# A change to a kernel

A Trainium2 kernel in raw Bass. Each change is traced through the code before it is run; then its result is given, and at the end why.

## The inputs

The reference program's inputs, by name, type and shape:

~~~text
x: float32 [2, 32, 512]
ctx_4096: float32 [2, 512, 512]
mask_1x1xSxS2_ff0: float32 [1, 1, 32, 512]
L0_xattn_x1_scale: float32 [1]
L0_xattn_x1_zp: float32 [1]
L0_xattn_x2_scale: float32 [1]
L0_xattn_x2_zp: float32 [1]
L0_attn_w_q: float32 [512, 512]
L0_attn_w_k: float32 [512, 512]
L0_attn_w_v: float32 [512, 512]
L0_attn_w_o: float32 [512, 512]
L0_ffn_router_w: float32 [512, 16]
L0_ffn_router_b: float32 [16]
L0_ffn_router_bias: float32 [16]
L0_ffn_ew1: float32 [16, 512, 128]
L0_ffn_eb1: float32 [16, 128]
L0_ffn_ew2: float32 [16, 512, 128]
L0_ffn_eb2: float32 [16, 128]
L0_ffn_ew3: float32 [16, 128, 512]
L0_ffn_eb3: float32 [16, 512]
L0_ffn_sw1: float32 [512, 256]
L0_ffn_sb1: float32 [256]
L0_ffn_sw2: float32 [512, 256]
L0_ffn_sb2: float32 [256]
L0_ffn_sw3: float32 [256, 512]
L0_ffn_sb3: float32 [512]
L1_xattn_Wq: float32 [4096, 512]
L1_xattn_Wk: float32 [1024, 512]
L1_xattn_Wv: float32 [1024, 512]
L1_xattn_Wo: float32 [512, 4096]
L1_xattn_q_norm_w: float32 [128]
L1_xattn_k_norm_w: float32 [128]
L1_attn_Wq: float32 [512, 512]
L1_attn_bq: float32 [512]
L1_attn_Wk: float32 [512, 512]
L1_attn_bk: float32 [512]
L1_attn_Wv: float32 [512, 512]
L1_attn_bv: float32 [512]
L1_attn_Wo: float32 [512, 512]
L1_attn_bo: float32 [512]
L1_ffn_W: float32 [512, 512]
L1_ffn_b: float32 [512]
L1_ffn_A: float32 [64, 512]
L1_ffn_B: float32 [512, 64]
L1_ffn_gate_w: float32 [4, 512]
L1_ffn_gate_b: float32 [4]
~~~

## The kernel

This version passes the check below. Parts that the changes do not touch are left out, as marked.

~~~python
from contextlib import ExitStack
import numpy as np
import concourse.bass as bass
from concourse import mybir
F32 = mybir.dt.float32
F32R = mybir.dt.float32r
BF16 = mybir.dt.bfloat16
ALU = mybir.AluOpType
ACT = mybir.ActivationFunctionType
AX_X = mybir.AxisListType.X
P = 128
B, S, D = 2, 32, 512
T = B * S
CTX = 512
KC = D // P
NH, DK = 32, 16
HPC = P // DK
E, INTER, GROUPS = 16, 128, 4
H, KVH, HD = 32, 8, 128
GH = H // KVH
LN_EPS = 1e-5
BIG = 1e30
RANKS = (8, 16, 32, 64)
THRESH4 = 4 * float(np.float32(0.001))
# ... lines 25 to 27 left out
C_QW, C_KW, C_RB, C_RBIAS, C_GB, C_Q = 408, 409, 410, 426, 442, 446
C_N = 450
FB_EB, FB_SB, FB_SB3, FB_N = 0, 2048, 2304, 2816
L_AG, L_BT, L_ROWS, L_QKB, L_N = 0, 272, 784, 2320, 2832
SLOT = 2048
# ... lines 33 to 37 left out
UNITS, TILES = 32, 8
KUNITS = 16
FILL_TO = {}
_n = 0
for _name, _k in FILL:
    FILL_TO[_name] = (_n, _n + _k)
# ... lines 44 to 50 stand in the diff
var_ready rstd_ready xn_ready xnT_psum xT_ready
xq_ready xqT_psum xqT_ready ctx_aff q2_ready mix_done x_new
kbd_ready qT_sb vbd_zero vbd_ready s_done s_shift e_done pt_ready o_done ot_ready
router_done lg_ready re_done gate_ready gateT_psum gateT_ready
silu_in silu_done h_ready hT_psum hT_ready
# ... lines 56 to 63 stand in the diff
    with ExitStack() as ctx:
        def sb(name, shape, dt=F32):
            return ctx.enter_context(nc.sbuf_tensor(name, shape, dt))
        s = {name: ctx.enter_context(nc.semaphore(name)) for name in SEMS}
        ring = sb("ring", [P, SLOTS, SLOT])
        with nc.sbuf_tensor("cts", [P, 2, B, SLOT], F32R) as cts, nc.sbuf_tensor("wsp", [P, 2, 2, SLOT], F32R) as wsp:
            pass
        lastw = sb("lastw", [P, 8, SLOT])
        kT = sb("kT", [P, KVH, B, CTX])
        V = sb("V", [P, 2, TILES, 512])
        r1 = sb("r1", [P, FB_N])
        r2 = sb("r2", [P, 3072])
        x = sb("x", [T, D])
        xn = sb("xn", [T, D])
        xT = sb("xT", [P, KC, T])
        cst = sb("cst", [P, C_N])
        ksq = sb("ksq", [P, 512])
        kn = sb("kn", [P, 3, 512])
        nmask = kn[:, 2, :]
        sc = sb("sc", [P, 260])
        ps = ctx.enter_context(nc.psum_tensor("ps", [P, 8, 512], F32))
        ctxn = V[:, 0]
        q2 = ring[:, SLOTS - 1, :].bitcast(BF16).rearrange("p (g n) -> p g n", n=512)
        vraw = V[:, 1].rearrange("p t n -> p (t n)")
        kraw = kT[:, 4:8].rearrange("p g b n -> p (g b n)")
        hi_lo = {("c", b): (cts[:, 0, b, :], cts[:, 1, b, :]) for b in range(B)}
# ... lines 90 to 98 stand in the diff
        prob, probT = r1[:, 0:512], r1[:, 512:1024]
        qTs = r1[:, 1024:1280].rearrange("p (c t) -> p c t", c=KC)
        ots = r1[:, 1280:1536].rearrange("p (c t) -> p c t", c=KC)
        kbd = r2[:, 0:2048].rearrange("p (b c h k) -> p b c h k", b=B, c=KC, h=HPC)
        vbd = r2[:, 2048:3072].rearrange("p (g e) -> p g e", e=64)
        xq, xqT = r1[0:T, 0:256].bitcast(BF16), r1[:, 256:384].bitcast(BF16).rearrange("p (k t) -> p k t", k=KC)
        onesb = r1[:, 384:400].bitcast(BF16)
        mixt = r1[0:T, 512:1024]
        fb = r1
        fa, fs, fh = r2[:, 0:512], r2[:, 512:1024], r2[:, 1024:1536]
        fhT = [r2[:, 1536 + 512 * i:2048 + 512 * i].rearrange("p (j h t) -> p j h t", j=4, h=2) for i in range(2)]
        fhTs = r2[:, 2560:2688].rearrange("p (h t) -> p h t", h=2)
        fss = r2[:, 2688:2816]
        fhs = r2[:, 2816:2944]
        gateT = r2[0:E, 2944:3008]
        qTx = r1[:, 0:2048].rearrange("p (g b n) -> p g b n", b=B, n=P)
        qsq, qn = r2[:, 0:512], [r2[:, 512:1024], r2[:, 1024:1536]]
        pb = [r2[:, 512 * i:512 * i + 512] for i in range(3)]
        ptb = [r2[:, 1536 + 512 * i:2048 + 512 * i] for i in range(2)]
# ... lines 118 to 123 stand in the diff
        of = lastw[:, 5, 0:256].rearrange("p (i t) -> p i t", i=4)
        xm, xmT = lastw[0:T, 5, 256:320], lastw[0:T, 5, 320:384]
        ident = cst[:, C_ID:C_ID + P]
        hmask = cst[:, C_HM:C_HM + HPC]
        st6, mv = sc[0:T, 0:6], sc[0:T, 6:8]
        ve, rstd = sc[0:T, 8:9], sc[0:T, 9:10]
# ... lines 130 to 135 stand in the diff
        kss = [sc[:, 72 + 4 * i:76 + 4 * i] for i in range(2)]
        kms = [sc[:, 80 + 4 * i:84 + 4 * i] for i in range(2)]
        rk = [sc[:, 88 + 4 * i:92 + 4 * i] for i in range(2)]
        lg, re, score, gate = sc[:, 96:112], sc[:, 112:128], sc[:, 128:144], sc[:, 144:160]
        gsel = sc[:, 160:168]
        gm, g4, pen4, rz = sc[:, 168:172], sc[:, 172:176], sc[:, 176:180], sc[:, 180:184]
        ms = sc[:, 184:200]
        pmx, psm, prc = sc[:, 200:216], sc[:, 216:232], sc[:, 232:248]
        ge, gsc = sc[0:T, 248:252], sc[0:T, 252:256]
        rw_t = sb("rw_t", [P, 64])
        pairs = r2[:, 0:256].rearrange("p (i j) -> p i j", j=16)
        pairs2 = r2[:, 256:512].rearrange("p (i j) -> p i j", j=16)
        def bank(n):
            return ps[:, n, :]
        def halves(n, lo=0, w=256):
            return [ps[T * h:T * h + T, n, lo:lo + w] for h in range(2)]
        def slot(i):
            return ring[:, i % SLOTS, :]
        def turned(n):
            return n // 4 - 3 if n % 4 == 1 and 0 <= n // 4 - 3 < KUNITS else None
        def ended(n0, n1):
# ... lines 157 to 169 stand in the diff
            def load_item(i):
                if i >= SLOTS:
                    sp.wait_ge(s["item_used"], i - SLOTS + 1)
                if i == SLOTS - 1:
                    sp.wait_ge(s["mix_done"], 1)
                sp.dma_start(slot(i), items_d[i]).then_inc(s[f"slot{i % SLOTS}"], 16)
# ... lines 176 to 190 stand in the diff
            sp.dma_start(rw_t[:, :], rw_d).then_inc(s["rw_in"], 16)
# ... lines 192 to 202 stand in the diff
            for g in range(4):
                sp.dma_start(nmask[S * g:S * g + S, :], mask_d).then_inc(s["mask_in"], 16)
            sp.wait_ge(s["kv_unit_done"], UNITS)
            for i in range(5):
                sp.dma_start(lastw[:, i, :], l1w_d[i]).then_inc(s[f"l1w_in{i}"], 16)
            sp.dma_start(late, late_d).then_inc(s["late_in"], 16)
            for i in range(ITEMS - 8 + SLOTS, ITEMS):
                load_item(i)
            for h in range(2):
                sp.wait_ge(s["fin_ready"], h + 1)
                sp.dma_start(out_d[:, 256 * h:256 * h + 256], x[:, 256 * h:256 * h + 256]).then_inc(s["out_done"], 16)
            sp.wait_ge(s["out_done"], 32)
        @block.tensor
        def _(pe):
            def fill(name):
                n0, n1 = FILL_TO[name]
                for n in range(n0, n1):
                    u, kc = n // 4, n % 4
                    part, tile = u // TILES, u % TILES
                    b, c = tile // 4, tile % 4
                    if kc == 0:
                        if 2 <= u < KUNITS + 2:
                            pe.wait_ge(s["kraw_ready"], u - 1)
# ... lines 226 to 236 stand in the diff
                        mm = pe.matmul(bank(u % 2), a, w, start=(kc == 0 and q == 0), stop=(kc == KC - 1 and q == 2))
                    if kc == KC - 1:
                        mm.then_inc(s["kv_unit_done"], 1)
                    ki = turned(n)
                    if ki is not None:
# ... lines 242 to 244 left out
                        for j in range(4):
                            mm = pe.transpose(ps[:, 2, P * j:P * j + P], kn[:, ki % 3, P * j:P * j + P], ident)
# ... lines 247 to 249 left out
            def turn_xn(n):
                pe.wait_ge(s["xn_ready"], n)
                for kc in range(KC):
                    mm = pe.transpose(ps[:, 5, T * kc:T * kc + T], xn[:, P * kc:P * kc + P], ident[0:T, 0:T])
                mm.then_inc(s["xnT_psum"], 1)
            def project(n, lhs, w, start=True, stop=True):
                for kc in range(KC):
                    for h in range(2):
                        mm = pe.matmul(halves(n)[h], lhs[:, kc, :], w[:, kc, 256 * h:256 * h + 256],
                                       start=(start and kc == 0), stop=(stop and kc == KC - 1), skip_group_check=True)
                return mm
# ... lines 261 to 267 left out
            mm.then_inc(s["xqT_psum"], 1)
            fill("quant")
            pe.wait_ge(s["xqT_ready"], 1)
# ... lines 271 to 318 left out
            project(6, ots, slot(I_WO).rearrange("p (k n) -> p k n", k=KC)).then_inc(s["item_used"], 1)
# ... lines 320 to 322 left out
            pe.wait_ge(s["rw_in"], 16)
# ... lines 324 to 385 left out
            pe.transpose(ps[0:E, 7, 256:256 + T], gate[0:T, :], ident[0:T, 0:T]).then_inc(s["gateT_psum"], 1)
# ... lines 387 to 436 left out
            for k in range(NU + 3):
# ... lines 438 to 444 left out
                if 0 <= u < NU:
# ... lines 446 to 448 left out
                    for j in range(4):
                        mm = pe.transpose(ps[:, (2, 5)[u % 2], P * j:P * j + P], pb[u % 3][:, P * j:P * j + P], ident)
                    mm.then_inc(s["ptx_psum"], 1)
                u = k - 3
                if 0 <= u < NU:
                    g, b = u // B, u % B
# ... lines 455 to 458 left out
                        mm = pe.matmul(ps[:, 3 + u % 2, 0:P], V[:, g // 4, 4 * b + j, HD * (g % 4):HD * (g % 4) + HD],
                                       ptb[u % 2][:, P * j:P * j + P], start=(j == 0), stop=(j == 3))
                    mm.then_inc(s["ox_done"], 1)
                if u >= 3 and u % 2 == 1:
                    out_heads(u // 2 - 1)
# ... lines 464 to 503 stand in the diff
            project(3, xT, l1w[4], stop=False)
            pe.wait_ge(s["xm_ready"], 1)
            pe.transpose(ps[0:T, 2, 0:T], xm, ident[0:T, 0:T]).then_inc(s["xmT_psum"], 1)
            pe.wait_ge(s["xmT_ready"], 1)
            for h in range(2):
                pe.matmul(halves(3)[h], xmT, late[0:T, L_BT + 256 * h:L_BT + 256 * h + 256],
                          start=False, stop=True, skip_group_check=True).then_inc(s["f_done"], 1)
        @block.vector
        def _(dve):
            steps = [0]
            def link(ins):
                steps[0] += 1
                ins.then_inc(s["dve_step"], 1)
                dve.wait_ge(s["dve_step"], steps[0])
            def evac(name):
                for u in ended(*FILL_TO[name]):
                    if 1 <= u <= KUNITS:
                        v = u - 1
                        dve.wait_ge(s["rk_ready"], v + 1)
                        for g in range(4):
                            cols = kn[:, v % 3, HD * g:HD * g + HD]
                            ins = dve.tensor_scalar(cols, cols, rk[v % 2][:, g:g + 1], None, ALU.mult)
                        ins.then_inc(s["kn_ready"], 1)
                    if u < KUNITS:
                        dve.wait_ge(s["ksq_done"], u + 1)
                        link(dve.tensor_reduce(kss[u % 2], ksq[:, :].rearrange("p (g d) -> p g d", d=HD), AX_X, ALU.add))
                        dve.tensor_scalar(kms[u % 2], kss[u % 2], 1.0 / HD, LN_EPS, ALU.mult, ALU.add)\
                           .then_inc(s["kms_ready"], 1)
                    for i in SPLIT_AFTER.get(u, ()):
                        split(i)
            def split(i):
                key, lo, n = PIECES[i]
                dve.wait_ge(s["high_done"], i + 1)
                hi, low = hi_lo[key]
                dve.tensor_tensor(low[:, lo:lo + n], raw[key][:, lo:lo + n], hi[:, lo:lo + n].bitcast(F32),
                                  ALU.subtract).then_inc(s["low_done"], 1)
            def normalise(n):
                link(dve.bn_stats(st6, x[:, :]))
                link(dve.bn_aggr(mv, st6))
                dve.tensor_scalar(ve, mv[:, 1:2], LN_EPS, None, ALU.add).then_inc(s["var_ready"], 1)
                dve.wait_ge(s["rstd_ready"], n + 1)
                ins = dve.tensor_scalar(xn[:, :], x[:, :], mv[:, 0:1], rstd, ALU.subtract, ALU.mult)
                if n:
# ... lines 547 to 558 stand in the diff
            dve.reciprocal(r1s, q[:, 0:1])
            dve.reciprocal(r2s, q[:, 2:3]).then_inc(s["scal_ready"], 1)
            dve.tensor_scalar(off1, q[:, 1:2], -1.0, QMID, ALU.mult, ALU.add)
            dve.tensor_scalar(off2, q[:, 3:4], -1.0, QMID, ALU.mult, ALU.add)
            dve.tensor_tensor(sss, q[:, 0:1], q[:, 2:3], ALU.mult)
            link(dve.tensor_tensor(nw, cst[:, C_QW:C_QW + 1], cst[:, C_KW:C_KW + 1], ALU.mult))
            link(dve.tensor_scalar(nw, nw, -1.0 / float(np.sqrt(HD)), None, ALU.mult))
            dve.wait_ge(s["x_in"], 16)
            normalise(0)
# ... lines 568 to 575 stand in the diff
            link(dve.tensor_scalar(row, row, off2[0:T, :], None, ALU.mult))
            for b in range(B):
                dve.wait_ge(s["ctx_aff"], b + 1)
                link(dve.tensor_scalar(ctxn[:, 4 * b:4 * b + 4, :], ctxn[:, 4 * b:4 * b + 4, :], 0.0, 255.0,
# ... lines 580 to 586 stand in the diff
            link(dve.tensor_tensor(mixt, ps[0:T, 3, :], mixt, ALU.add))
            link(dve.scalar_tensor_tensor(x[:, :], mixt, sss[0:T, :], x[:, :], ALU.mult, ALU.add))
            normalise(1)
            evac("mix")
            evac("ln1")
            dve.wait_ge(s["item_used"], I_WK + 1)
            for b in range(B):
                kTp = ps[:, 3, 0:256].rearrange("p (c b k) -> p c b k", c=KC, b=B)[:, :, b, :]
                for c in range(KC):
                    ins = dve.tensor_tensor(kbd[:, b, c, :, :], kTp[:, c, :].unsqueeze(1).to_broadcast([P, HPC, S]),
                                            hmask.unsqueeze(2).to_broadcast([P, HPC, S]), ALU.mult)
                ins.then_inc(s["kbd_ready"], 1)
            evac("heads")
            s3 = bank(7).rearrange("p (g k) -> p g k", k=S)
            e3 = bank(3).rearrange("p (g k) -> p g k", k=S)
            wide = [P, 16, S]
            dve.wait_ge(s["s_done"], 1)
            link(dve.tensor_reduce(mx, s3, AX_X, ALU.max))
            dve.tensor_tensor(s3, s3, mx.unsqueeze(2).to_broadcast(wide), ALU.subtract).then_inc(s["s_shift"], 1)
            dve.wait_ge(s["e_done"], 1)
            link(dve.tensor_reduce(sm, e3, AX_X, ALU.add))
# ... lines 608 to 618 left out
            dve.tensor_tensor(lg, ps[:, 7, 0:E], cst[:, C_RB:C_RB + E], ALU.add).then_inc(s["lg_ready"], 1)
            dve.wait_ge(s["lg_ready"], 1)
            dve.tensor_reduce(rz[:, 0:1], lg, AX_X, ALU.max, negate=True).then_inc(s["lg_ready"], 1)
# ... lines 622 to 641 left out
            dve.tensor_tensor(gate, gate, score, ALU.mult).then_inc(s["gate_ready"], 1)
# ... lines 643 to 647 left out
            def inner(r):
                eb = fb[:, 1024 * r:1024 * r + 1024]
                dve.wait_ge(s["item_used"], (I_W1A, I_W1B)[r] + 2)
                dve.tensor_tensor(fa, bank(3), eb[:, 0:512], ALU.add).then_inc(s["silu_in"], 1)
            def gated(r):
# ... lines 653 to 658 left out
                for j in range(4):
                    ins = dve.scalar_tensor_tensor(fh[:, P * j:P * j + P], fs[:, P * j:P * j + P],
                                                   gsel[:, 4 * r + j:4 * r + j + 1], bank(4)[:, P * j:P * j + P],
                                                   ALU.mult, ALU.mult)
                ins.then_inc(s["h_ready"], 1)
            dve.wait_ge(s["fb_in"], 16)
# ... lines 665 to 669 left out
            dve.tensor_tensor(fss, ps[:, 7, 0:P], fb[:, FB_SB:FB_SB + P], ALU.add).then_inc(s["silu_in"], 1)
            dve.tensor_tensor(fhs, ps[:, 7, P:2 * P], fb[:, FB_SB + P:FB_SB + 2 * P], ALU.add).then_inc(s["x_new"], 1)
            dve.wait_ge(s["silu_done"], 2)
            dve.wait_ge(s["x_new"], 1)
            dve.tensor_tensor(fhs, fhs, fss, ALU.mult).then_inc(s["h_ready"], 1)
# ... lines 675 to 684 left out
            for m in range(4):
                dve.wait_ge(s["qsq_done"], m + 1)
                link(dve.tensor_reduce(kms_q(m), qsq.rearrange("p (g d) -> p g d", d=HD), AX_X, ALU.add))
                dve.tensor_scalar(kms_q(m), kms_q(m), 1.0 / HD, LN_EPS, ALU.mult, ALU.add).then_inc(s["qms_ready"], 1)
# ... lines 689 to 691 left out
                dve.tensor_tensor(qn[m % 2].rearrange("p (g d) -> p g d", d=HD),
                                  bank((3, 4, 6, 7)[m]).rearrange("p (g d) -> p g d", d=HD),
                                  kms_q(m).unsqueeze(2).to_broadcast([P, 4, HD]), ALU.mult).then_inc(s["qn_ready"], 1)
            evac("q0")
            evac("rest")
            dve.wait_ge(s["mask_in"], 64)
            link(dve.tensor_scalar(nmask, nmask, -1.0, None, ALU.mult))
            dve.wait_ge(s["qnT_psum"], 4)
            NU = KVH * B
            def out_copy(u):
                g, b = u // B, u % B
                dve.wait_ge(s["ox_done"], u + 1)
                dve.tensor_copy(otx[:, GH * g:GH * g + GH, S * b:S * b + S],
                                ps[:, 3 + u % 2, 0:P].rearrange("p (h t) -> p h t", h=GH)).then_inc(s["otx_ready"], 1)
            for u in range(NU + 2):
                if u < NU:
# ... lines 708 to 710 left out
                    dve.tensor_tensor_reduce(pb[u % 3], bank(u % 2), nmask, 1.0, 3.0e38, ALU.add, ALU.min,
                                             pmx[:, u:u + 1]).then_inc(s["pmax_ready"], 1)
                if u >= 1 and u <= NU:
                    v = u - 1
                    dve.wait_ge(s["pexp_done"], v + 1)
                    link(dve.reciprocal(prc[:, v:v + 1], psm[:, v:v + 1]))
                    dve.tensor_scalar(pb[v % 3], pb[v % 3], prc[:, v:v + 1], None, ALU.mult).then_inc(s["pn_ready"], 1)
                if u >= 4:
                    out_copy(u - 4)
            for u in range(NU - 2, NU):
# ... lines 721 to 764 stand in the diff
            link(dve.tensor_reduce(top, ge, AX_X, ALU.max))
            link(dve.reciprocal(inv, top))
            link(dve.tensor_tensor(f[:, 0:1], top, inv, ALU.mult))
            for i in range(1, 4):
# ... lines 769 to 784 stand in the diff
            def evac(name):
                n0, n1 = FILL_TO[name]
                for n in range(n0, n1):
                    u = n // 4
                    ki = turned(n)
                    if ki is not None:
                        act.wait_ge(s["kT_psum"], ki + 1)
                        g, b, c = 4 * (ki // TILES), ki % TILES // 4, ki % 4
                        act.activation(kT[:, g:g + 4, b, P * c:P * c + P],
                                       bank(2).rearrange("p (g n) -> p g n", g=4), ACT.Copy).then_inc(s["kT_ready"], 1)
                    if n % 4 != 3:
                        continue
                    if u < KUNITS:
                        act.wait_ge(s["kv_unit_done"], u + 1)
                        if u >= 3:
                            act.wait_ge(s["kT_psum"], u - 2)
                        act.activation(kn[:, u % 3, :], bank(u % 2), ACT.Copy).then_inc(s["kraw_ready"], 1)
                        act.wait_ge(s["kraw_ready"], u + 1)
                        if u:
                            act.wait_ge(s["kms_ready"], u)
                        act.activation(ksq[:, :], kn[:, u % 3, :], ACT.Square).then_inc(s["ksq_done"], 1)
                    else:
                        act.wait_ge(s["kv_unit_done"], u + 1)
# ... lines 808 to 814 stand in the diff
                        split(i)
            def split(i):
                key, lo, n = PIECES[i]
                act.wait_ge(s[f"raw_in{i}"], 16)
                if key[0] == "w" and key[1] >= 2:
                    act.wait_ge(s["kv_unit_done"], TILES * (key[1] - 1))
                act.activation(hi_lo[key][0][:, lo:lo + n], raw[key][:, lo:lo + n], ACT.Copy)\
                   .then_inc(s["high_done"], 1)
            def copy_xT(n):
# ... lines 824 to 847 stand in the diff
            evac("ln1")
            act.wait_ge(s["item_used"], I_WQ + 1)
            act.activation(qTs, ps[:, 4, 0:256].rearrange("p (c t) -> p c t", c=KC), ACT.Copy).then_inc(s["qT_sb"], 1)
            act.wait_ge(s["item_used"], I_WV + 1)
            act.wait_ge(s["vbd_zero"], 1)
            for c in range(KC):
                act.activation(vbd[S * c:S * c + S, :, DK * c:DK * c + DK],
                               ps[S * c:S * c + S, 6, 0:256].rearrange("p (g d) -> p g d", d=DK), ACT.Copy)\
# ... lines 856 to 858 left out
            act.activation(bank(3), bank(7), ACT.Exp, scale=0.25).then_inc(s["e_done"], 1)
            evac("soft1")
            act.wait_ge(s["o_done"], 1)
            act.activation(ots, ps[:, 4, 0:256].rearrange("p (c t) -> p c t", c=KC), ACT.Copy).then_inc(s["ot_ready"], 1)
# ... lines 863 to 866 left out
            act.activation(re, lg, ACT.Exp, bias=rz[:, 0:1], accum_out=rz[:, 1:2]).then_inc(s["re_done"], 1)
            def copy_hT(n, dst, w):
                act.wait_ge(s["hT_psum"], n)
                act.activation(dst, ps[:, 5, 0:w], ACT.Copy).then_inc(s["hT_ready"], 1)
# ... lines 871 to 880 left out
            copy_hT(1, r2[:, 1536:2048], 512)
            copy_hT(2, r2[:, 2560:2688], P)
            evac("ffn3")
            copy_hT(3, r2[:, 2048:2560], 512)
            evac("ffn4")
            act.wait_ge(s["gateT_psum"], 1)
            act.activation(gateT, ps[0:E, 7, 256:256 + T], ACT.Copy).then_inc(s["gateT_ready"], 1)
            evac("ln3")
            copy_xT(3)
            def copy_qT(m):
                act.wait_ge(s["qnT_psum"], m + 1)
                for a in range(2):
                    act.activation(qTx[:, 4 * a + m].rearrange("p b (j t) -> p b j t", j=GH),
                                   bank(5).rearrange("p (j a b t) -> p a b j t", j=GH, a=2, b=B)[:, a], ACT.Copy,
                                   scale=nw).then_inc(s["qTx_ready"], 1)
            for m in range(4):
                act.wait_ge(s["item_used"], I_XQ + 2 * m + 2)
                if m:
                    act.wait_ge(s["qms_ready"], m)
                act.activation(qsq, bank((3, 4, 6, 7)[m]), ACT.Square).then_inc(s["qsq_done"], 1)
                if m:
# ... lines 902 to 907 stand in the diff
                if u < NU:
                    act.wait_ge(s["pmax_ready"], u + 1)
                    act.activation(pb[u % 3], pb[u % 3], ACT.Exp, bias=pmx[:, u:u + 1], scale=-1.0,
                                   accum_out=psm[:, u:u + 1]).then_inc(s["pexp_done"], 1)
                if u >= 2:
                    v = u - 2
                    act.wait_ge(s["ptx_psum"], v + 1)
                    if v >= 2:
# ... lines 916 to 934 stand in the diff
        @block.gpsimd
        def _(pool):
            def evac(name):
                for u in ended(*FILL_TO[name]):
                    if u < KUNITS:
                        pool.wait_ge(s["kms_ready"], u + 1)
                        pool.tensor_tensor(rk[u % 2], kms[u % 2], nhalf, ALU.pow).then_inc(s["rk_ready"], 1)
            def rsqrt_var(n):
                pool.wait_ge(s["var_ready"], n + 1)
                pool.tensor_tensor(rstd, ve, nhalf[0:T, 0:1], ALU.pow).then_inc(s["rstd_ready"], 1)
# ... lines 945 to 957 left out
            for m in range(4):
                pool.wait_ge(s["qms_ready"], m + 1)
                pool.tensor_tensor(kms_q(m), kms_q(m), nhalf, ALU.pow).then_inc(s["rq_ready"], 1)
# ... lines 961 to 964 left out
def kernel(**inputs):
# ... lines 966 to 975 left out
    ctx_d = ctx.reshape(B, KC, P, D).transpose(2, 0, 1, 3).reshape(P, B * KC, D)
    tri = lambda n: rep(np.tril(np.ones((n, n), f32), -1))
    cst_d = np.concatenate([
        np.eye(P, dtype=f32), np.kron(np.eye(HPC, dtype=f32), np.ones((DK, 1), f32)), tri(16), tri(4),
# ... lines 980 to 984 left out
    kv_d = np.stack([chunks(w).reshape(P, SLOT) for w in (
# ... lines 986 to 1006 left out
        np.repeat(eb.transpose(2, 1, 0, 3).reshape(2, 2048), T, axis=0),
        np.repeat(sbs.transpose(1, 0, 2).reshape(2, 256), T, axis=0), rep(i["L0_ffn_sb3"])], axis=1)
# ... lines 1009 to 1016 left out
    qkb = np.concatenate([np.repeat(i[f"L1_attn_b{n}"].reshape(2, 256), T, axis=0) for n in "qk"], axis=1)
# ... lines 1018 to 1029 left out
~~~

## The check

Each version is built for the chip and then run in the instruction-level simulator with its race detector on. The run must end, and the outputs must be finite and agree with the reference within bounds. A version can fail by a data race, a semaphore race, a deadlock, NaN or inf, wrong values, a read of memory that it has not written, or a refusal by the build. The simulator fills memory that was never written with NaN and refuses most reads of bytes that still belong to an earlier tile. The race detector takes semaphore waits and drains, with what follows from them, as order. Queue order serves between TensorE's matmuls and transposes, except in the row-tile case below; on another engine it does not order a compute instruction's write after an earlier compute instruction's read, whatever the distance. It also counts as data races, when nothing orders them, two engines on one PSUM bank and 32-partition quadrant, reads included; two matmuls from different row tiles of one tiling mode into one bank and quadrant; and two Pool instructions in which different Q7 cores both read or both write the same 16 partitions, the cores being counted from each operand's start partition. A wait on an engine's compute instruction covers its earlier compute instructions. Most reads of SBUF or PSUM bytes last written under another tensor's name are refused, padding included.

## Change 1, to the kernel above

~~~diff
--- before.py
+++ after.py
@@ -44,7 +44,8 @@
     _n += _k
 assert _n == 4 * UNITS
 SEMS = """
-x_in cst_in fb_in rw_in ctx_in0 ctx_in1 raw_in0 raw_in1 raw_in2 raw_in3 raw_in4 raw_in5 raw_in6 raw_in7 mask_in
+x_in cst_in fb_in rw_in ctx_in0 ctx_in1 raw_in0 raw_in1 raw_in2 raw_in3 raw_in4 raw_in5 raw_in6 raw_in7
+raw_in8 raw_in9 raw_in10 raw_in11 mask_in
 late_in l1w_in0 l1w_in1 l1w_in2 l1w_in3 l1w_in4 out_done
 slot0 slot1 slot2 slot3 slot4 item_used high_done low_done
 dve_step act_step pool_step const_ready scal_ready
@@ -56,8 +57,8 @@
 qsq_done qms_ready rq_ready qn_ready qnT_psum qTx_ready
 kv_unit_done kraw_ready ksq_done kms_ready rk_ready kn_ready kT_psum kT_ready v_ready
 sx_done pmax_ready pexp_done pn_ready ptx_psum ptx_ready ox_done otx_ready
-lq_done lk_done lv_done lqk_sb lv_sb vg_ready vg2_ready qd_psum kd_psum qd_ready kd_ready ls_done ls_shift le_done
-at_ready lo_done of_ready ly_done
+lq_done lk_done lv_done lqk_sb vg_ready vg2_ready qd_psum kd_psum qd_ready kd_ready ls_done ls_shift le_done
+at_ready lo_done lo_ready of_psum of_ready ly_done
 xa_done ge_in ge_done xm_ready xmT_psum xmT_ready f_done fin_ready
 """.split()
 def build(nc, x_d, cst_d, fb_d, rw_d, ctx_d, kv_d, items_d, mask_d, late_d, l1w_d, out_d):
@@ -90,9 +91,9 @@
         hi_lo |= {("w", p): (wsp[:, p % 2, 0, :], wsp[:, p % 2, 1, :]) for p in range(4)}
         raw = {("c", b): vraw[:, SLOT * b:SLOT * b + SLOT] for b in range(B)}
         raw |= {("w", p): (kraw, vraw)[p // 2][:, SLOT * (p % 2):SLOT * (p % 2) + SLOT] for p in range(4)}
-        PIECES = [(key, lo, n) for lo in (0, SLOT // 2) for key in (("c", 0), ("w", 0)) for n in (SLOT // 2,)]
+        PIECES = [(key, 512 * kc, 512) for kc in range(KC) for key in (("c", 0), ("w", 0))]
         PIECES += [(key, 0, SLOT) for key in (("c", 1), ("w", 1), ("w", 2), ("w", 3))]
-        SPLIT_AFTER = {0: (4,), 1: (5,), TILES: (6,), 2 * TILES: (7,)}
+        SPLIT_AFTER = {0: (8,), 1: (9,), TILES: (10,), 2 * TILES: (11,)}
         l1w = [lastw[:, i, :].rearrange("p (k n) -> p k n", k=KC) for i in range(5)]
         otx = lastw[:, 5, :].rearrange("p (h t) -> p h t", t=T)
         late = lastw[:, 6:8, :].rearrange("p a n -> p (a n)")[:, 0:L_N]
@@ -118,6 +119,8 @@
         qd = r1[0:DK, 0:2048].rearrange("p (n t) -> p n t", t=T)
         kd = r2[0:DK, 0:2048].rearrange("p (n t) -> p n t", t=T)
         lq, lk = r1[:, 2048:2304], r1[:, 2304:2560]
+        QBANKS, KBANKS = (3, 4, 5, 6), (7, 0, 1, 2)
+        lo = r1[:, 0:256]
         lv, vg = kn[0:T, 0, :], kn[0:T, 1, :].rearrange("p (d t) -> p d t", t=32)
         vg2 = r1[:, 2560:2816].rearrange("p (d t) -> p d t", t=16)
         lp, at = r2[:, 2048:2560], r2[:, 2560:3072]
@@ -130,6 +133,7 @@
         nhalf = sc[:, 10:14]
         r1s, r2s, off1, off2, sss, rsum, row = (sc[:, 14:15], sc[:, 15:16], sc[:, 16:17], sc[:, 17:18], sc[:, 18:19],
                                                 sc[0:T, 19:20], sc[0:T, 20:21])
+        rstd2 = sc[:, 9:10]
         qmid = sc[:, 21:22]
         nw = sc[:, 22:23]
         mx, sm, rc = sc[:, 24:40], sc[:, 40:56], sc[:, 56:72]
@@ -157,13 +161,12 @@
             return [u for u in range(UNITS) if n0 <= 4 * u + 3 < n1]
         def kms_q(m):
             return sc[:, 112 + 4 * m:116 + 4 * m]
-        def kd_cols(j):
-            return r2[0:DK, 512 * j:512 * j + 512]
-        def of_part(j, c):
-            return of[NH * j:NH * j + NH, :, :].rearrange("p i (c t) -> p i c t", c=4)[:, :, c:c + 2, :]
-        def o_part(j, c):
-            v = ps[0:NH, 4 + c:6 + c, 0:256].rearrange("p c (t i e) -> p e i c t", t=16, e=4)
-            return v[:, j]
+        def copy_qk(copy, eng, first):
+            for dst, banks, psum, ready in ((qd, QBANKS, "qd_psum", "qd_ready"), (kd, KBANKS, "kd_psum", "kd_ready")):
+                for j in range(first, 4, 2):
+                    eng.wait_ge(s[psum], j + 1)
+                    copy(dst[:, 8 * j:8 * j + 8, :], ps[0:DK, banks[j], :].rearrange("p (n t) -> p n t", t=T))\
+                        .then_inc(s[ready], 1)
         block = ctx.enter_context(nc.Block())
         @block.sync
         def _(sp):
@@ -176,15 +179,17 @@
             def load_raw(i):
                 key, lo, n = PIECES[i]
                 if key == ("w", 2):
-                    sp.wait_ge(s["low_done"], 5)
+                    sp.wait_ge(s["low_done"], 9)
                 sp.dma_start(raw[key][:, lo:lo + n], kv_d[key[1] + 2 * (key[0] == "w")][:, lo:lo + n])\
                   .then_inc(s[f"raw_in{i}"], 16)
+            for i in range(8):
+                load_raw(i)
             sp.dma_start(x[:, :], x_d).then_inc(s["x_in"], 16)
-            load_raw(0)
-            load_raw(2)
-            sp.dma_start(ctxn[:, 0:4, :], ctx_d[:, 0:4, :]).then_inc(s["ctx_in0"], 16)
-            load_raw(4)
-            load_raw(5)
+            sp.dma_start(cst[:, :], cst_d).then_inc(s["cst_in"], 16)
+            for b in range(B):
+                sp.dma_start(ctxn[:, 4 * b:4 * b + 4, :], ctx_d[:, 4 * b:4 * b + 4, :]).then_inc(s[f"ctx_in{b}"], 16)
+            load_raw(8)
+            load_raw(9)
             load_item(0)
             for i in range(1, 4):
                 load_item(i)
@@ -192,11 +197,11 @@
             for i in range(4, 9):
                 load_item(i)
                 if i == 6:
-                    load_raw(6)
+                    load_raw(10)
                 if i == 7:
                     sp.wait_ge(s["item_used"], I_WO + 1)
                     sp.dma_start(fb[:, :], fb_d).then_inc(s["fb_in"], 16)
-            load_raw(7)
+            load_raw(11)
             for i in range(9, ITEMS - 8 + SLOTS):
                 load_item(i)
             sp.wait_ge(s["kT_psum"], KUNITS)
@@ -226,11 +231,11 @@
                         if u >= KUNITS + 2:
                             pe.wait_ge(s["v_ready"], u - KUNITS - 1)
                     if u == 0:
-                        pe.wait_ge(s["low_done"], 2 + 2 * (kc // 2))
+                        pe.wait_ge(s["low_done"], 2 + 2 * kc)
                     if kc == 0 and u == 4:
-                        pe.wait_ge(s["low_done"], 5)
+                        pe.wait_ge(s["low_done"], 9)
                     if kc == 0 and tile == 0 and part:
-                        pe.wait_ge(s["low_done"], 5 + part)
+                        pe.wait_ge(s["low_done"], 9 + part)
                     hi, lo = (v[:, 512 * kc:512 * kc + 512] for v in hi_lo["w", part])
                     chi, clo = (v[:, 512 * kc + P * c:512 * kc + P * c + P] for v in hi_lo["c", b])
                     for q, (a, w) in enumerate(((chi, hi), (chi, lo), (clo, hi))):
@@ -464,40 +469,53 @@
             out_heads(KVH - 1)
             turn_xn(4)
             pe.wait_ge(s["xT_ready"], 4)
-            for i, n, done in ((0, 0, "lq_done"), (1, 1, "lk_done"), (2, 2, "lv_done")):
+            for i, done in ((0, "lq_done"), (1, "lk_done")):
                 pe.wait_ge(s[f"l1w_in{i}"], 16)
-                project(n, xT, l1w[i]).then_inc(s[done], 1)
-            for w, (src, banks, done) in enumerate(((lq, (3, 4, 5, 6), "qd_psum"), (lk, (7, 0, 1, 2), "kd_psum"))):
+                project(i, xT, l1w[i]).then_inc(s[done], 1)
+            for w, (src, banks, done) in enumerate(((lq, QBANKS, "qd_psum"), (lk, KBANKS, "kd_psum"))):
                 pe.wait_ge(s["lqk_sb"], w + 1)
                 for q in range(4):
-                    if w == 1 and q == 3:
-                        pe.wait_ge(s["lv_sb"], 1)
                     for j in range(4):
                         hh = 4 * q + j
                         mm = pe.transpose(ps[0:DK, banks[q], P * j:P * j + P], src[:, DK * hh:DK * hh + DK], ident)
                     mm.then_inc(s[done], 1)
+            pe.wait_ge(s["l1w_in2"], 16)
             pe.wait_ge(s["qd_ready"], 4)
+            project(3, xT, l1w[2]).then_inc(s["lv_done"], 1)
             pe.wait_ge(s["kd_ready"], 4)
-            for tt in range(16):
-                for c in range(4):
-                    t = 16 * c + tt
-                    mm = pe.matmul(ps[S * c:S * c + S, 3, NH * tt:NH * tt + NH], qd[:, :, t], kd[:, :, t],
-                                   start=True, stop=True)
-            mm.then_inc(s["ls_done"], 1)
-            pe.wait_ge(s["at_ready"], 1)
+            for f in range(2):
+                for tt in range(8):
+                    for c in range(4):
+                        t = 16 * c + 8 * f + tt
+                        mm = pe.matmul(ps[S * c:S * c + S, 4 + f, NH * tt:NH * tt + NH], qd[:, :, t], kd[:, :, t],
+                                       start=True, stop=True)
+                mm.then_inc(s["ls_done"], 1)
             pe.wait_ge(s["vg2_ready"], 4)
-            for tt in range(16):
-                for c in range(4):
-                    mm = pe.matmul(ps[0:NH, 4 + c, DK * tt:DK * tt + DK], at[NH * c:NH * c + NH, NH * tt:NH * tt + NH],
-                                   vg2[NH * c:NH * c + NH, :, tt], start=True, stop=True)
-            mm.then_inc(s["lo_done"], 1)
+            for f in range(2):
+                pe.wait_ge(s["at_ready"], f + 1)
+                for tt in range(8):
+                    for c in range(4):
+                        t = 8 * f + tt
+                        mm = pe.matmul(ps[S * c:S * c + S, 6 + f, DK * tt:DK * tt + DK],
+                                       at[NH * c:NH * c + NH, NH * t:NH * t + NH], vg2[NH * c:NH * c + NH, :, t],
+                                       start=True, stop=True)
+                mm.then_inc(s["lo_done"], 1)
+            for f in range(2):
+                pe.wait_ge(s["lo_ready"], f + 1)
+                for j in range(4):
+                    for c in range(4):
+                        src = lo[S * c:S * c + S, P * f:P * f + P].rearrange("p (t i j) -> p j i t", i=4, j=4)[:, j]
+                        dst = ps[S * j:S * j + S, c, 0:64].rearrange("p (i t) -> p i t", i=4)
+                        mm = pe.matmul(dst[:, :, 8 * f:8 * f + 8], ident[S * c:S * c + S, S * c:S * c + S], src,
+                                       start=True, stop=True)
+            mm.then_inc(s["of_psum"], 1)
             pe.wait_ge(s["l1w_in3"], 16)
-            pe.wait_ge(s["of_ready"], 8)
-            project(0, of, l1w[3]).then_inc(s["ly_done"], 1)
+            pe.wait_ge(s["of_ready"], 1)
+            project(4, of, l1w[3]).then_inc(s["ly_done"], 1)
             turn_xn(5)
             pe.wait_ge(s["xT_ready"], 5)
             for kc in range(KC):
-                mm = pe.matmul(ps[0:T, 1, 0:68], xT[:, kc, :], late[:, L_AG + 68 * kc:L_AG + 68 * kc + 68],
+                mm = pe.matmul(ps[0:T, 4, 0:68], xT[:, kc, :], late[:, L_AG + 68 * kc:L_AG + 68 * kc + 68],
                                start=(kc == 0), stop=(kc == KC - 1))
             mm.then_inc(s["xa_done"], 1)
             pe.wait_ge(s["l1w_in4"], 16)
@@ -547,12 +565,21 @@
                     ins.then_inc(s["xn_ready"], 1)
                 else:
                     link(ins)
+            def centre(n):
+                link(dve.bn_stats(st6, x[:, :]))
+                link(dve.bn_aggr(mv, st6))
+                dve.tensor_scalar(ve, mv[:, 1:2], LN_EPS, None, ALU.add).then_inc(s["var_ready"], 1)
+                dve.tensor_scalar(xn[:, :], x[:, :], mv[:, 0:1], None, ALU.subtract).then_inc(s["xn_ready"], 1)
+                dve.wait_ge(s["rstd_ready"], n + 1)
+                link(dve.tensor_copy(rstd2[T:P, :], rstd))
             def add_halves(n):
                 a = dve.tensor_tensor(x[:, 0:256], halves(n)[0], x[:, 0:256], ALU.add)
                 link(a)
                 link(dve.tensor_tensor(x[:, 256:512], halves(n)[1], x[:, 256:512], ALU.add))
             dve.memset(nhalf, -0.5).then_inc(s["const_ready"], 1)
             dve.memset(onesb, 1.0).then_inc(s["const_ready"], 1)
+            for i in range(8):
+                split(i)
             dve.wait_ge(s["cst_in"], 16)
             q = cst[:, C_Q:C_Q + 4]
             dve.tensor_copy(r1[0:T, 400:432].bitcast(BF16), ident[0:T, 0:T]).then_inc(s["const_ready"], 1)
@@ -568,8 +595,6 @@
             link(dve.tensor_scalar(xn[:, :], xn[:, :], r1s[0:T, :], q[0:T, 1:2], ALU.mult, ALU.add))
             link(dve.tensor_scalar(xn[:, :], xn[:, :], 0.0, 255.0, ALU.max, ALU.min))
             dve.tensor_scalar(xq, xn[:, :], MAGIC, MAGIC + QMID, ALU.add, ALU.subtract).then_inc(s["xq_ready"], 1)
-            for i in range(4):
-                split(i)
             dve.wait_ge(s["xq_ready"], 1)
             link(dve.tensor_reduce(rsum, xq, AX_X, ALU.add))
             link(dve.scalar_tensor_tensor(row, off1[0:T, :], float(CTX), rsum, ALU.mult, ALU.add))
@@ -580,7 +605,8 @@
                                        ALU.max, ALU.min))
                 dve.tensor_scalar(q2[:, 4 * b:4 * b + 4, :], ctxn[:, 4 * b:4 * b + 4, :], MAGIC, MAGIC + QMID,
                                   ALU.add, ALU.subtract).then_inc(s["q2_ready"], 1)
-            evac("start")
+                if b == 0:
+                    evac("start")
             evac("quant")
             dve.wait_ge(s["mix_done"], 1)
             link(dve.tensor_scalar(mixt, ps[0:T, 4, :], off1[0:T, :], row, ALU.mult, ALU.add))
@@ -721,44 +747,52 @@
                 out_copy(u)
             dve.wait_ge(s["item_used"], ITEMS)
             add_halves(7)
-            normalise(4)
+            centre(4)
             dve.wait_ge(s["late_in"], 16)
             qkb = late[:, L_QKB:L_QKB + 512]
             rows = late[0:T, L_ROWS:L_ROWS + 1536]
             dve.wait_ge(s["lq_done"], 1)
-            dve.tensor_tensor(lq, ps[:, 0, 0:256], qkb[:, 0:256], ALU.add).then_inc(s["lqk_sb"], 1)
+            dve.scalar_tensor_tensor(lq, ps[:, 0, 0:256], rstd2, qkb[:, 0:256], ALU.mult, ALU.add)\
+               .then_inc(s["lqk_sb"], 1)
             dve.wait_ge(s["lk_done"], 1)
-            dve.tensor_tensor(lk, ps[:, 1, 0:256], qkb[:, 256:512], ALU.add).then_inc(s["lqk_sb"], 1)
+            dve.scalar_tensor_tensor(lk, ps[:, 1, 0:256], rstd2, qkb[:, 256:512], ALU.mult, ALU.add)\
+               .then_inc(s["lqk_sb"], 1)
+            copy_qk(dve.tensor_copy, dve, 1)
             dve.wait_ge(s["lv_done"], 1)
-            dve.tensor_tensor(lv[:, 0:256], halves(2)[0], rows[:, 0:256], ALU.add)
-            dve.tensor_tensor(lv[:, 256:512], halves(2)[1], rows[:, 256:512], ALU.add).then_inc(s["lv_sb"], 1)
-            for j, n in enumerate((7, 0, 1, 2)):
-                dve.wait_ge(s["kd_psum"], j + 1)
-                dve.tensor_copy(kd_cols(j), ps[0:DK, n, :]).then_inc(s["kd_ready"], 1)
-                if j == 0:
-                    dve.wait_ge(s["lv_sb"], 1)
-                    dve.transpose(kn[0:T, 1, :], lv).then_inc(s["vg_ready"], 1)
+            for h in range(2):
+                ins = dve.scalar_tensor_tensor(lv[:, 256 * h:256 * h + 256], halves(3)[h], rstd2[T * h:T * h + T, :],
+                                               rows[:, 256 * h:256 * h + 256], ALU.mult, ALU.add)
+            link(ins)
+            dve.transpose(kn[0:T, 1, :], lv).then_inc(s["vg_ready"], 1)
+            half = [P, 8, S]
+            for f in range(2):
+                dve.wait_ge(s["ls_done"], f + 1)
+                s3 = bank(4 + f)[:, 0:256].rearrange("p (g k) -> p g k", k=S)
+                m = mx[:, 8 * f:8 * f + 8]
+                link(dve.tensor_reduce(m, s3, AX_X, ALU.max))
+                dve.tensor_tensor(lp[:, 256 * f:256 * f + 256].rearrange("p (g k) -> p g k", k=S), s3,
+                                  m.unsqueeze(2).to_broadcast(half), ALU.subtract).then_inc(s["ls_shift"], 1)
+            for f in range(2):
+                cols = slice(256 * f, 256 * f + 256)
+                dve.wait_ge(s["le_done"], f + 1)
+                link(dve.scalar_tensor_tensor(lp[:, cols], bank(4 + f)[:, 0:256], THRESH4, lp[:, cols],
+                                              ALU.is_gt, ALU.mult))
+                dve.transpose(at[:, cols], lp[:, cols]).then_inc(s["at_ready"], 1)
+            link(dve.tensor_reduce(sm, lp.rearrange("p (g k) -> p g k", k=S), AX_X, ALU.add))
+            link(dve.reciprocal(rc, sm))
+            for f in range(2):
+                dve.wait_ge(s["lo_done"], f + 1)
+                dve.tensor_tensor(lo[:, P * f:P * f + P].rearrange("p (t d) -> p t d", d=DK),
+                                  bank(6 + f)[:, 0:P].rearrange("p (t d) -> p t d", d=DK),
+                                  rc[:, 8 * f:8 * f + 8].unsqueeze(2).to_broadcast([P, 8, DK]), ALU.mult)\
+                   .then_inc(s["lo_ready"], 1)
             link(dve.tensor_tensor(x[:, :], x[:, :], rows[:, 512:1024], ALU.add))
-            dve.wait_ge(s["ls_done"], 1)
-            s3 = bank(3).rearrange("p (g k) -> p g k", k=S)
-            l3 = lp.rearrange("p (g k) -> p g k", k=S)
-            link(dve.tensor_reduce(mx, s3, AX_X, ALU.max))
-            dve.tensor_tensor(l3, s3, mx.unsqueeze(2).to_broadcast(wide), ALU.subtract).then_inc(s["ls_shift"], 1)
-            dve.wait_ge(s["le_done"], 1)
-            link(dve.scalar_tensor_tensor(bank(3), bank(3), THRESH4, lp, ALU.is_gt, ALU.mult))
-            link(dve.tensor_reduce(sm, s3, AX_X, ALU.add))
-            link(dve.reciprocal(rc, sm))
-            link(dve.tensor_tensor(l3, s3, rc.unsqueeze(2).to_broadcast(wide), ALU.mult))
-            dve.transpose(at, lp).then_inc(s["at_ready"], 1)
-            dve.wait_ge(s["lo_done"], 1)
-            for j in range(4):
-                dve.tensor_copy(of_part(j, 0), o_part(j, 0)).then_inc(s["of_ready"], 1)
             dve.wait_ge(s["ly_done"], 1)
-            add_halves(0)
-            normalise(5)
+            add_halves(4)
+            centre(5)
             link(dve.tensor_tensor(x[:, :], x[:, :], rows[:, 1024:1536], ALU.add))
             dve.wait_ge(s["xa_done"], 1)
-            link(dve.tensor_tensor(gsc, ps[0:T, 1, 64:68], cst[0:T, C_GB:C_GB + 4], ALU.add))
+            link(dve.scalar_tensor_tensor(gsc, ps[0:T, 4, 64:68], rstd, cst[0:T, C_GB:C_GB + 4], ALU.mult, ALU.add))
             dve.tensor_reduce(rz[0:T, 0:1], gsc, AX_X, ALU.max, negate=True).then_inc(s["ge_in"], 1)
             dve.wait_ge(s["ge_done"], 1)
             top, inv, f = rz[0:T, 1:2], rz[0:T, 2:3], gm[0:T, :]
@@ -769,16 +803,15 @@
                 if i > 1:
                     link(dve.tensor_tensor(ge[:, i - 1:i], ge[:, i - 1:i], ge[:, i - 2:i - 1], ALU.max))
                 link(dve.scalar_tensor_tensor(f[:, i:i + 1], ge[:, i - 1:i], top, f[:, 0:1], ALU.is_lt, ALU.mult))
-            lo = 0
-            for i, hi in enumerate(RANKS):
-                ins = dve.tensor_scalar(xm[:, lo:hi], ps[0:T, 1, lo:hi], f[:, i:i + 1], None, ALU.mult)
-                lo = hi
+            for i, (a, b) in enumerate(zip((0,) + RANKS, RANKS)):
+                ins = dve.tensor_scalar(xm[:, a:b], ps[0:T, 4, a:b], f[:, i:i + 1], None, ALU.mult)
             ins.then_inc(s["xm_ready"], 1)
             dve.wait_ge(s["xmT_psum"], 1)
             dve.tensor_copy(xmT, ps[0:T, 2, 0:T]).then_inc(s["xmT_ready"], 1)
             for h in range(2):
                 dve.wait_ge(s["f_done"], 2)
-                dve.tensor_tensor(x[:, 256 * h:256 * h + 256], halves(3)[h], x[:, 256 * h:256 * h + 256], ALU.add)\
+                cols = x[:, 256 * h:256 * h + 256]
+                dve.scalar_tensor_tensor(cols, halves(3)[h], rstd2[T * h:T * h + T, :], cols, ALU.mult, ALU.add)\
                    .then_inc(s["fin_ready"], 1)
         @block.scalar
         def _(act):
@@ -808,7 +841,7 @@
                         if u == KUNITS:
                             act.wait_ge(s["q2_ready"], 2)
                         if u == KUNITS + TILES:
-                            act.wait_ge(s["low_done"], 8)
+                            act.wait_ge(s["low_done"], 12)
                         act.activation(V[:, u // TILES - 2, u % TILES, :], bank(u % 2), ACT.Copy)\
                            .then_inc(s["v_ready"], 1)
                     for i in SPLIT_AFTER.get(u, ()):
@@ -824,24 +857,20 @@
                 act.wait_ge(s["xnT_psum"], n)
                 act.activation(xT[:, :, :], ps[:, 5, 0:256].rearrange("p (k t) -> p k t", k=KC), ACT.Copy)\
                    .then_inc(s["xT_ready"], 1)
-            act.dma_start(cst[:, :], cst_d).then_inc(s["cst_in"], 16)
-            for i in (1, 3):
-                key, lo, n = PIECES[i]
-                act.dma_start(raw[key][:, lo:lo + n], kv_d[2][:, lo:lo + n]).then_inc(s[f"raw_in{i}"], 16)
-            act.dma_start(ctxn[:, 4:8, :], ctx_d[:, 4:8, :]).then_inc(s["ctx_in1"], 16)
             act.wait_ge(s["const_ready"], 1)
             act.activation(sc[:, 256:257], nhalf[:, 0:1], ACT.Copy)
-            for i in range(4):
+            for i in range(8):
                 split(i)
             act.wait_ge(s["scal_ready"], 1)
-            act.wait_ge(s["xqT_psum"], 1)
-            act.activation(xqT, ps[:, 5, 0:128].bitcast(BF16).rearrange("p (k t) -> p k t", k=KC), ACT.Copy)\
-               .then_inc(s["xqT_ready"], 1)
             for b in range(B):
                 act.wait_ge(s[f"ctx_in{b}"], 16)
                 act.activation(ctxn[:, 4 * b:4 * b + 4, :], ctxn[:, 4 * b:4 * b + 4, :], ACT.Identity,
                                bias=cst[:, C_Q + 3:C_Q + 4], scale=r2s).then_inc(s["ctx_aff"], 1)
-            evac("start")
+                if b == 0:
+                    evac("start")
+            act.wait_ge(s["xqT_psum"], 1)
+            act.activation(xqT, ps[:, 5, 0:128].bitcast(BF16).rearrange("p (k t) -> p k t", k=KC), ACT.Copy)\
+               .then_inc(s["xqT_ready"], 1)
             evac("quant")
             evac("mix")
             copy_xT(1)
@@ -902,6 +931,7 @@
                     copy_qT(m - 1)
             evac("q0")
             copy_qT(3)
+            act.activation(sc[:, 257:258], nhalf[:, 0:1], ACT.Exp)
             evac("rest")
             NU = KVH * B
             for u in range(NU + 2):
@@ -916,19 +946,20 @@
                         act.wait_ge(s["ox_done"], v - 1)
                     act.activation(ptb[v % 2], bank((2, 5)[v % 2]), ACT.Copy).then_inc(s["ptx_ready"], 1)
             copy_xT(4)
-            for j, n in enumerate((3, 4, 5, 6)):
-                act.wait_ge(s["qd_psum"], j + 1)
-                act.activation(r1[0:DK, 512 * j:512 * j + 512], ps[0:DK, n, :], ACT.Copy).then_inc(s["qd_ready"], 1)
+            copy_qk(lambda out, src: act.activation(out, src, ACT.Copy), act, 0)
             act.wait_ge(s["vg_ready"], 1)
             for c in range(4):
                 tb, th = c // 2, c % 2
                 act.activation(vg2[S * c:S * c + S, :, :], vg[S * tb:S * tb + S, :, 16 * th:16 * th + 16], ACT.Copy)\
                    .then_inc(s["vg2_ready"], 1)
-            act.wait_ge(s["ls_shift"], 1)
-            act.activation(lp, lp, ACT.Exp, scale=0.25).then_inc(s["le_done"], 1)
-            act.wait_ge(s["lo_done"], 1)
-            for j in range(4):
-                act.activation(of_part(j, 2), o_part(j, 2), ACT.Copy).then_inc(s["of_ready"], 1)
+            for f in range(2):
+                act.wait_ge(s["ls_shift"], f + 1)
+                act.activation(lp[:, 256 * f:256 * f + 256], lp[:, 256 * f:256 * f + 256], ACT.Exp, scale=0.25)\
+                   .then_inc(s["le_done"], 1)
+            act.wait_ge(s["of_psum"], 1)
+            act.activation(of.rearrange("p i (c t) -> p i c t", c=4),
+                           ps[:, 0:4, 0:64].rearrange("p c (i t) -> p i c t", i=4), ACT.Copy)\
+               .then_inc(s["of_ready"], 1)
             copy_xT(5)
             act.wait_ge(s["ge_in"], 1)
             act.activation(ge, gsc, ACT.Exp, bias=rz[0:T, 0:1]).then_inc(s["ge_done"], 1)
~~~

### Trace

1. The hunks in order.
- SEMS: raw_in8..11, lo_ready and of_psum are added; lv_sb is removed.
- PIECES: eight 512-column pieces of c0 and w0, then c1, w1, w2, w3. SPLIT_AFTER becomes 8..11.
- Names: QBANKS, KBANKS, lo = r1[:,0:256], rstd2 = sc[:,9:10], copy_qk.
- Sync queue: all raw, cst and ctx loads; w2 waits for low_done 9.
- TensorE: new low_done thresholds; v projected into bank 3; scores in banks 4 and 5, outputs in 6 and 7, a regroup into banks 0..3, ly and xa in bank 4.
- ScalarE: DMAs removed, eight splits, reordered start, copy_qk, Exp in halves, a single `of` copy, a dummy Exp.

2. Pieces. i=0 is c0[0:512], i=1 is w0[0:512], i=7 is w0[1536:2048], i=8 is c1, i=11 is w3. TensorE at u=0 waits for `2 + 2 * kc`: kc=0 gives 2 and kc=3 gives 8, which are exactly the two pieces of chunk kc. At u=4 it waits for 9 (c1); parts 1, 2 and 3 wait for 10, 11 and 12. Closed.

3. Reuse of raw space. w2 lands on c0's bytes of vraw and w3 on c1's. `sp.wait_ge(s["low_done"], 9)` covers pieces 0..8, and the w3 load follows on the same queue after that wait. The V write at u=24 waits for low_done 12. kraw is overwritten from ki=8, transposed during unit 11, after TensorE waited for 10 at u=8. Closed.

4. Could the start order deadlock? VectorE's splits need high_done, which ScalarE posts after const_ready 1, VectorE's first memset. scal_ready follows VectorE's splits. ScalarE gives ctx_aff 1 before evac("start"); VectorE waits for ctx_aff 1 before its own evac("start"), so kms_ready is reachable. ctx_aff 2 follows on both. ScalarE's later xqT copy comes before evac("quant"), and TensorE waits for xqT_ready only after fill("quant"). TensorE's lines before the xqT_psum increment are left out, but xq_ready is posted before VectorE's evac, so no printed line forms a cycle.

5. `centre`. xn = x - mean; xn_ready reaches 4 and then 5, matching turn_xn(4) and turn_xn(5). Pool writes rstd on partitions 0..63 after var_ready; VectorE waits for rstd_ready and copies it to partitions 64..127 with `link(dve.tensor_copy(rstd2[T:P, :], rstd))`. So all 128 rows of rstd2 are written before `lq` reads them. The copy has a single input, so there are no two SBUF inputs to disagree.

6. Arithmetic. q, k and v become rstd * psum + bias. xm stays unscaled and enters bank 3 through late B; the final instruction scales the whole sum. gsc is scaled by rstd before the gate. This equals the earlier form in exact arithmetic.

7. Are the new scalar_tensor_tensor operands legal? For `lq`: in0 is PSUM bank 0, the scalar is rstd2 starting at partition 0, and in1 is qkb at partition 0. Equal. `gsc`: rstd at 0, cst at 0. Equal.

8. lv: `dve.scalar_tensor_tensor(lv[:, 256 * h:256 * h + 256], halves(3)[h], rstd2[T * h:T * h + T, :], rows[...]`. At h=0 the scalar starts at partition 0 and rows = late[0:T] at 0. At h=1 in0 is ps[64:128, 3], the scalar is sc[64:128, 9:10], and rows still starts at 0. The two SBUF inputs start at 64 and 0. The Trainium skill (VectorE, two Vector instructions with no wait between them) states that the compiler back end compares the start partitions of the SBUF inputs, pointer scalar included, of scalar_tensor_tensor among others, and refuses a difference with NCC_IBIR297. Its stated exemption is a pointer scalar in PSUM; here the scalar lies in sc, which is SBUF. This follows to a refusal.

9. The final sum repeats it: `dve.scalar_tensor_tensor(cols, halves(3)[h], rstd2[T * h:T * h + T, :], cols, ...)`. At h=1 the scalar starts at 64 and cols = x[0:T] at 0. The old form was a tensor_tensor with one PSUM and one SBUF input, so it had no pair to compare.

10. TensorE row tiles. Scores read qd and kd from partition 0, one row tile. Outputs use row tile c into quadrant c of bank 6+f. The regroup uses row tile c into bank c, with j choosing the quadrant. No bank and quadrant receives two row tiles, so the row-tile rule is kept.

11. Bank reuse. kd's banks 0 and 1 are written after lqk_sb 2, so both q and k have been read. Bank 3 takes v after qd_ready 4. Scores start after kd_ready 4. ls_done 1 releases bank 4 while TensorE writes bank 5. Bank 3 in the regroup is written after lo_ready, later on VectorE than the lv reads. Banks 0..3 are read by ScalarE, and TensorE waits for of_ready 1 before proceeding. xa reuses bank 4 after xn_ready 5, which follows add_halves(4). Closed.

12. SBUF reuse and layout. lo overlaps qd in r1, but VectorE writes it after lo_done, which follows TensorE's score reads. lo's 16 columns per t split as (i j); dst goes to partition 32j+n, bank c, columns (i t), and the `of` copy rearranges to (c t), as the removed of_part did. rc[:, 8f:8f+8] matches row 32c+n and step t. Closed.

13. Semaphores. qd_ready and kd_ready receive two increments from each engine, and TensorE waits only for the total of 4. vg_ready follows the linked lv writes. No remaining printed user of lv_sb is visible.

14. Weighing. The schedule, banks and values hold in the printed lines. The two h=1 instructions give a pointer scalar and a tensor input in SBUF different start partitions, 64 against 0, whatever the schedule. That is met while building, before any run, so the forecast is a refusal by the build.

Verdict before the run: the build refuses it (chance of passing: 14 in 100).

### Result

The version passed the check.

## Why change 1 passed

A near version failed with a data race:

~~~text
PsumBankConflict: PSUM bank conflict (core 0): PE WRITE(ps) and the earlier PE WRITE(ps) both use PSUM bank 0, partitions 0-31, and nothing orders them: the earlier instruction is PE instruction #1125 and engine PE is only synchronized with PE instructions through #1092. PSUM collision: two Tensor Engine matmuls from different row tiles (stationary operands at SBUF partitions 0 and 32, tiling mode 32x32) write the same PSUM bank quadrant (partitions 0-31 and 0-31) without ordering. The PE array runs different row tiles of one tiling mode concurrently; on trn2 this is NRT error 1004 (PSUM_COLLISION) at 4 or more fp32 columns per matmul and silently wrong sums at 1-2 columns.
[cut]
~~~

From that version to this one:

~~~diff
--- before.py
+++ after.py
@@ -506,11 +506,11 @@
                     for c in range(4):
                         src = lo[S * c:S * c + S, P * f:P * f + P].rearrange("p (t i j) -> p j i t", i=4, j=4)[:, j]
-                        dst = ps[S * j:S * j + S, 0, 0:256].rearrange("p (i c t) -> p i c t", i=4, c=4)
-                        mm = pe.matmul(dst[:, :, c, 8 * f:8 * f + 8], ident[S * c:S * c + S, S * c:S * c + S], src,
+                        dst = ps[S * j:S * j + S, c, 0:64].rearrange("p (i t) -> p i t", i=4)
+                        mm = pe.matmul(dst[:, :, 8 * f:8 * f + 8], ident[S * c:S * c + S, S * c:S * c + S], src,
                                        start=True, stop=True)
             mm.then_inc(s["of_psum"], 1)
             pe.wait_ge(s["l1w_in3"], 16)
             pe.wait_ge(s["of_ready"], 1)
-            project(1, of, l1w[3]).then_inc(s["ly_done"], 1)
+            project(4, of, l1w[3]).then_inc(s["ly_done"], 1)
             turn_xn(5)
             pe.wait_ge(s["xT_ready"], 5)
@@ -789,5 +789,5 @@
             link(dve.tensor_tensor(x[:, :], x[:, :], rows[:, 512:1024], ALU.add))
             dve.wait_ge(s["ly_done"], 1)
-            add_halves(1)
+            add_halves(4)
             centre(5)
             link(dve.tensor_tensor(x[:, :], x[:, :], rows[:, 1024:1536], ALU.add))
@@ -958,5 +958,6 @@
                    .then_inc(s["le_done"], 1)
             act.wait_ge(s["of_psum"], 1)
-            act.activation(of[:, :, :], ps[:, 0, 0:256].rearrange("p (i t) -> p i t", i=4), ACT.Copy)\
+            act.activation(of.rearrange("p i (c t) -> p i c t", c=4),
+                           ps[:, 0:4, 0:64].rearrange("p c (i t) -> p i c t", i=4), ACT.Copy)\
                .then_inc(s["of_ready"], 1)
             copy_xT(5)
~~~

The easiest place to break was the regroup. Its matmuls take `lo[S * c:S * c + S, ...]` and `ident[S * c:...]`, so c is the row tile, while j picks the output quadrant. For one j, four row tiles write the same quadrant with no wait between them.

The near version sent all four to bank 0 at different columns. The message reports stationary operands at partitions 0 and 32, both writing bank 0, partitions 0-31. That is j=0 with c=0 and c=1, likely both at f=0, since the message does not give the loop values. Disjoint columns do not help. The message and the Trainium skill's PSUM page agree that different row tiles of one tiling mode may not write one bank and quadrant unordered. The skill page states this as a chip hazard, so the near version would be at risk there (not run).

Here `ps[S * j:S * j + S, c, 0:64]` gives each row tile its own bank; f=0 and f=1 of one c share a row tile. The ScalarE copy gathers `ps[:, 0:4, 0:64]`, and the output projection and `add_halves(4)` move to bank 4, whose scores were read before `lo_ready`. The kernel before the change had no regroup matmuls: VectorE and ScalarE copies through `of_part` did that work.

The trace in hindsight. Step 8 went wrong. The operand starts it read from `rstd2[T * h:T * h + T, :]` are right: at h=1 the scalar starts at 64 and `rows` at 0. It assumed that the check's build applies the vendor back end's refusal NCC_IBIR297 to this `scalar_tensor_tensor`. The run did not refuse it. Skill page and result disagree here.

The code did show that no hang hazard was at stake: in0 is PSUM, so there is only one SBUF tensor input. In the same VectorE section `is_A` needs two, and `hold_next` describes exactly such a scalar, which only holds the next instruction. Step 8 weighed neither clause.

Step 9 repeats the assumption; its lines are in the passing version and were not refused either. Step 14 then forecast the refusal whatever the schedule, and the verdict left only 14 in 100 for a pass. Step 10 closed the real risk correctly, with bank c for row tile c, and step 14 agreed that the banks hold; the verdict turned on steps 8 and 9 instead.

To carry over. When a change adds small matmuls whose stationary operands start at different 32-partition rows, check that no two row tiles of one tiling mode write one PSUM bank and quadrant unordered, even at disjoint columns. A vendor-compiler refusal quoted on a skill page is not by itself proof that this check's build makes the same test.
